# A change to a kernel

A Trainium2 kernel in raw Bass. Each change is traced through the code before it is run; then its result is given, and at the end why.

## The inputs

From the reference program:

~~~python
kernel_name = 'mk_prb_d2_jaxref_r4_bc7f5e'
~~~

The reference program's inputs, by name, type and shape:

~~~text
L0_attn_x: float32 [16, 512, 256]
L0_attn_Wq: float32 [256, 1024]
L0_attn_Wk: float32 [256, 256]
L0_attn_Wv: float32 [256, 256]
L0_attn_Wo: float32 [1024, 256]
L0_attn_polarity_direction: float32 [16]
L0_attn_gtp_gamma: float32 [16]
L0_ffn_g1: float32 [256]
L0_ffn_w_qkv: float32 [256, 768]
L0_ffn_w_o: float32 [256, 256]
L0_ffn_g2: float32 [256]
L0_ffn_w_router: float32 [256, 8]
L0_ffn_w1: float32 [8, 256, 512]
L0_ffn_w2: float32 [8, 512, 256]
L1_attn_w_qkv: float32 [768, 256]
L1_attn_w_out: float32 [256, 256]
L1_attn_b_out: float32 [256]
L1_ffn_W_r: float32 [256, 256]
L1_ffn_W_k: float32 [256, 256]
L1_ffn_W_v: float32 [256, 256]
L1_ffn_mu_r: float32 [256]
L1_ffn_mu_k: float32 [256]
~~~

## The kernel

This version passes the check below. Parts that the changes do not touch are left out, as marked.

~~~python
from contextlib import ExitStack
import concourse.bass as bass
from concourse import mybir
F32 = mybir.dt.float32
BF16 = mybir.dt.bfloat16
F16 = mybir.dt.float16
I32 = mybir.dt.int32
U32 = mybir.dt.uint32
ALU = mybir.AluOpType
ACT = mybir.ActivationFunctionType
AX = mybir.AxisListType
P = 128
B, T, D = 16, 512, 256
NT = T // P
NC = D // P
HS, DS = 16, 16
# ... lines 17 to 30 left out
QUERY = "hhhmml"
KEY = "hmlhmh"
class Room:
    pass
def wait(eng, sem, n):
    if n > 0:
        eng.wait_ge(sem, n)
class Attention:
# ... lines 39 to 52 left out
        self.out_copied = sem(name + "_out_copied")
        self.out_ready = sem(name + "_out_ready")
    def at(self, u):
# ... lines 56 to 58 left out
def pe_attention(pe, nc, A, R, scores, value, between):
    U, H, rows = A.units, A.H, A.rows
    lag = LOOK + 2
    for n in range(U + lag + H):
# ... lines 63 to 66 left out
        if 0 <= q < U // H:
# ... lines 68 to 74 left out
            part = -(-nt // H)
# ... lines 76 to 147 left out
class SmallSetup:
    QUERY = "hhhmml"
    KEY = "hmlhmh"
# ... lines 151 to 171 left out
    def rotate(self, dve, a):
        nc, w = self.nc, self.work[a]
        dve.wait_ge(self.s.product, 4 * a + 4)
        nc.vector.tensor_tensor(w[0], w[0], w[2], ALU.subtract).then_inc(self.s.rot_ready, 1)
        nc.vector.tensor_tensor(w[1], w[1], w[3], ALU.add).then_inc(self.s.rot_ready, 1)
    def high(self, act, a):
        for e in range(2):
            act.wait_ge(self.s.rot_ready, 2 * a + e + 1)
            self.nc.scalar.copy(self.R.parts[2 * a + e][:, 0, :], self.work[a][e]).then_inc(self.s.high_done, 1)
    def rest(self, dve, a):
        for e in range(2):
            dve.wait_ge(self.s.high_done, 2 * a + e + 1)
            self.nc.vector.tensor_tensor(self.work[a][2 + e], self.work[a][e], self.R.parts[2 * a + e][:, 0, :], ALU.subtract).then_inc(self.s.rest_ready, 1)
    def mid(self, act, a):
        for e in range(2):
            act.wait_ge(self.s.rest_ready, 2 * a + e + 1)
            self.nc.scalar.copy(self.R.parts[2 * a + e][:, 1, :], self.work[a][2 + e]).then_inc(self.s.mid_done, 1)
# ... lines 189 to 227 left out
class SmallAttention:
# ... lines 229 to 242 left out
        self.out_copied = sem(name + "_out_copied")
# ... lines 244 to 247 left out
    def at(self, u):
# ... lines 249 to 258 left out
def pe_small_attention(pe, nc, A, R, at_end=None, bank_free=None):
    H = A.H
    for n in range(A.units + SPREAD_LAG + 3):
# ... lines 262 to 293 left out
        if 0 <= q < A.quads:
# ... lines 295 to 300 left out
            part = -(-nt // H)
# ... lines 302 to 365 left out
def pool_small_attention(pool, nc, A, R, between=None):
    for q in range(A.quads):
        m = R.neg_max[:, q * A.H:(q + 1) * A.H]
        rest = R.sums[:, q * A.H:(q + 1) * A.H]
# ... lines 370 to 382 left out
    R.bank = [ps(f"bank{i}", [P, 512], F32) for i in range(8)]
    R.S, R.PT, R.OT, R.SPREAD = R.bank[0:BANKS], R.bank[4:6], R.bank[6], R.bank[7]
# ... lines 385 to 388 left out
    R.sums = sb("sums", [P, 256], F32)
# ... lines 390 to 396 left out
    R.w_qkv = sb("w_qkv", [P, NC, 3 * D], F32)
    R.w_o = sb("w_o", [P, 4, D], F32)
# ... lines 399 to 427 left out
def layer0(nc, a, x1_d, xf_d, gt_d, K):
    ctx = ExitStack()
    with ctx:
        def sb(name, shape, dt):
            return ctx.enter_context(nc.sbuf_tensor("l0_" + name, shape, dt))
        def ps(name, shape, dt):
            return ctx.enter_context(nc.psum_tensor("l0_" + name, shape, dt))
# ... lines 435 to 440 left out
        R.ident, R.ident_b, R.minus_half = K.ident, K.ident_b, K.minus_half
# ... lines 442 to 458 left out
        xnT = sb("xnT", [P, NC, T], F32)
# ... lines 460 to 466 left out
        R.outT = sb("outT", [P, 8, T], F32)
# ... lines 468 to 630 left out
        def sum_up(dve):
            for t in range(NT):
                dve.wait_ge(s.out0_ready, 2 * (t // 2) + 2)
                nc.vector.tensor_tensor(xp[:, t, :], R.bank[6 + t // 2][:, (t % 2) * D:(t % 2 + 1) * D], xp[:, t, :], ALU.add).then_inc(s.sum_ready, 1)
# ... lines 635 to 914 left out
def experts(nc, a, x1_d, xf_d, gt_d, K):
    ctx = ExitStack()
    with ctx:
        def sb(name, shape, dt):
            return ctx.enter_context(nc.sbuf_tensor("moe_" + name, shape, dt))
# ... lines 920 to 924 left out
        bank = [ctx.enter_context(nc.psum_tensor(f"moe_bank{i}", [P, 512], F32)) for i in range(8)]
        ident = K.ident
# ... lines 927 to 936 left out
        before = sb("before", [P, P], F32)
# ... lines 938 to 942 left out
        count = sb("count", [P, 1], F32)
# ... lines 944 to 946 left out
        rest = sb("rest", [P, NT, P], F32)
# ... lines 948 to 969 left out
        counted, totals, turned, spread = sem("counted"), sem("totals"), sem("turned"), sem("spread")
# ... lines 971 to 1186 left out
                    choose(NT * C)
            nc.all_engine_barrier(sems_to_clear=range(lo, hi))
class Ring:
    def __init__(self, banks, ready, free):
# ... lines 1191 to 1208 stand in the diff
    with ctx:
        def sb(name, shape, dt):
            return ctx.enter_context(nc.sbuf_tensor("l1_" + name, shape, dt))
        def ps(name, shape, dt):
            return ctx.enter_context(nc.psum_tensor("l1_" + name, shape, dt))
        numbers = []
        def sem(name):
            v = ctx.enter_context(nc.semaphore("l1_" + name))
            numbers.append(v.num)
            return v
# ... lines 1219 to 1225 stand in the diff
        pts = sb("pts", [P, 2, H, NT, P], F32)
        max_parts = sb("max_parts", [P, 2, P], BF16)
        neg_max = sb("neg_max", [P, 2 * UNITS], F32)
        max_rest = sb("max_rest", [P, 2, H], F32)
        recip = sb("recip", [P, 2, NT * H], F32)
        wide = sb("wide", [P, 2, T], F32)
        vpad = [sb(f"vpad{k}", [P, NT, HS, 32], F32) for k in range(2)]
        qs = [sb(f"qs{k}", [P, HS, T], BF16) for k in range(2)]
        ks = [sb(f"ks{k}", [P, HS, T], BF16) for k in range(2)]
        outT = sb("outT", [P, 4, T], F32)
        cos = sb("cos", [P, T], F32)
        sin = sb("sin", [P, T], F32)
        w_qkv = sb("w_qkv", [P, NC, 3 * D], F32)
        w_o = sb("w_o", [P, 4, D], F32)
        w_rkv = sb("w_rkv", [P, 3, NC, D], F32)
        mu = sb("mu", [P, 2, NC], F32)
        one_mu = sb("one_mu", [P, 2, NC], F32)
# ... lines 1243 to 1245 left out
        total = [sb(f"total{k}", [P, NT, D], F32) for k in range(2)]
# ... lines 1247 to 1251 left out
        xnT = sb("xnT", [P, NC, T + 1], F32)
        mixT = sb("mixT", [P, 2, NC, T], F32)
        prevT = sb("prevT", [P, 2, NC, T], F32)
# ... lines 1255 to 1258 left out
        s.scores_ready, s.max_ready, s.split, s.max_turned, s.max_placed, s.t_ready, s.exp_ready, s.pv_ready, s.out_copied = (
            sem(n) for n in ("scores_ready", "max_ready", "split", "max_turned", "max_placed", "t_ready", "exp_ready", "pv_ready", "out_copied"))
        s.w_ready = sem("w_ready")
        W = Ring(bank[6:8], s.w_ready, [sem("w_free0"), sem("w_free1")])
# ... lines 1263 to 1266 left out
        s.stacked = [sem("stacked0"), sem("stacked1")]
        s.prev_ready, s.mix_ready, s.key_done, s.gate_done, s.summed, s.total_ready = (
            sem(n) for n in ("prev_ready", "mix_ready", "key_done", "gate_done", "summed", "total_ready"))
        s.widened = sem("widened")
        s.stored = [sem("stored0"), sem("stored1")]
        lo, hi = K.sem_range(numbers)
        FIRST, LAST = -2 * UNITS, B * UNITS + 32
        LN_STEPS = 3 * NT + 1
        def at(u):
            return u // UNITS, u % UNITS // (NT * H), u // H % NT, u % H
        def there(c):
            return 0 <= c < B
        with nc.Block() as block:
            @block.sync
            def _(sp):
                sp.wait_ge(s.setup, 1)
                v = a["w_out"].rearrange("(g i d) n -> i d g n", g=4, i=4)
                for i in range(4):
                    sp.dma_start(w_o[32 * i:32 * i + DS, :, :], v[i]).then_inc(s.loaded, 16)
                sp.dma_start(w_qkv[:, :, :], a["w_qkv1"].rearrange("(c p) n -> p c n", p=P)).then_inc(s.loaded, 16)
                for k, n in enumerate(("W_r", "W_k", "W_v")):
                    sp.dma_start(w_rkv[:, k, :, :], a[n].rearrange("(c p) n -> p c n", p=P)).then_inc(s.loaded, 16)
# ... lines 1289 to 1295 left out
            def _(pool):
                nc.gpsimd.memset(w_o[:, :, :], 0.0).then_inc(s.setup, 1)
# ... lines 1298 to 1318 left out
        with nc.Block() as block:
            @block.tensor
            def _(pe):
# ... lines 1322 to 1333 left out
                def turned_scores(u):
                    b, g, qt, i = at(u)
# ... lines 1336 to 1343 left out
                def values_of(q):
                    b, g, qt, _ = at(q * H)
                    pe.wait_ge(s.exp_ready, (q + 1) * H)
                    if qt == 0:
                        wait(pe, s.out_copied, q // NT)
                    if q % QUADS == 0:
                        for half in range(2):
                            pe.wait_ge(*W.emptied(("v", b, half)))
                    for j in range(NT):
                        for i in range(H):
# ... lines 1354 to 1433 stand in the diff
                    if 0 <= n < B * UNITS:
                        scores(n)
                    q = n - (H - 1) - TURN
                    if q % H == 0 and 0 <= q < B * UNITS:
                        turn(q // H)
                    u = n - LT
                    if 0 <= u < B * UNITS:
                        turned_scores(u)
                    q = n - LT - PV
                    if q % H == 0 and 0 <= q < B * UNITS:
# ... lines 1444 to 1482 stand in the diff
                    dve.wait_ge(s.scores_ready, n + 1)
                    nc.vector.tensor_reduce(neg_max[:, n % (2 * UNITS):n % (2 * UNITS) + 1], S[n % SB][:, :], AX.X, ALU.max,
                                            negate=True).then_inc(s.max_ready, 1)
                def products(c, k):
# ... lines 1487 to 1490 left out
                    key = ("qk", c, k)
                    dve.wait_ge(s.w_ready, W.count(key))
                    nc.vector.tensor_tensor(w[e][:, :], W.bank(key)[:, :], cos[:, :], ALU.mult)
                    nc.vector.tensor_tensor(w[3 - e][:, :], W.bank(key)[:, :], sin[:, :], ALU.mult).then_inc(W.emptied(key)[0], 1)
                def mix(c, k, d):
                    dve.wait_ge(s.prev_ready, 4 * c + 2 * (1 - k) + d + 1)
                    nc.vector.scalar_tensor_tensor(mixT[:, k, d, :], xnT[:, d, 1:T + 1], mu[:, k, d:d + 1], prevT[:, k, d, :],
                                                   ALU.mult, ALU.add).then_inc(s.mix_ready, 1)
                def reciprocals(b, g):
                    key = ("sums", b, g)
                    dve.wait_ge(s.w_ready, W.count(key))
                    nc.vector.reciprocal(recip[:, g % 2, :], W.bank(key)[:, DS::32]).then_inc(W.emptied(key)[0], 1)
                def normalize(b, g):
                    key = ("spread", b, g)
                    dve.wait_ge(s.w_ready, W.count(key))
                    nc.vector.tensor_tensor(outT[:, g, :], outT[:, g, :], W.bank(key)[:, :], ALU.mult).then_inc(W.emptied(key)[0], 1)
                def add_out(b, half):
                    key = ("out", b, half)
                    to = total[b % 2][:, 2 * half:2 * half + 2, :]
                    dve.wait_ge(s.w_ready, W.count(key))
                    dve.wait_ge(s.total_ready, 2 * b + half + 1)
                    nc.vector.tensor_tensor(to, W.bank(key)[:, :].rearrange("p (t d) -> p t d", t=2), to, ALU.add).then_inc(W.emptied(key)[0], 1)
                def gate_values(c, half):
                    key = ("val", c, half)
                    dve.wait_ge(s.w_ready, W.count(key))
                    dve.wait_ge(s.gate_done, 2 * c + half + 1)
                    g = gate[:, 2 * half:2 * half + 2, :]
                    nc.vector.tensor_tensor(g, W.bank(key)[:, :].rearrange("p (t d) -> p t d", t=2), g, ALU.mult).then_inc(W.emptied(key)[0], 1)
                def statistics(c, t):
                    if t == 0:
                        dve.wait_ge(s.x_loaded[c % 2], 16 * (c // 2 + 1))
                    nc.vector.bn_stats(stats[:, t, :], x[c % 2][:, t, :]).then_inc(s.ln, 1)
# ... lines 1523 to 1529 left out
                def centre(c, t):
                    dve.wait_ge(s.pow_done, c + 1)
                    if t == 0 and c > 0:
                        dve.wait_ge(s.w_ready, W.count(("xT", c - 1, 1)))
                    nc.vector.tensor_scalar(xn[:, t, :], x[c % 2][:, t, :], moments[:, t, 0:1], rstd[:, t:t + 1],
                                            ALU.subtract, ALU.mult).then_inc(s.ln, 1)
                def copy_xT(c):
                    key = ("xT", c, 1)
                    dve.wait_ge(s.w_ready, W.count(key))
                    wait(dve, s.prev_ready, 4 * c)
                    nc.vector.tensor_copy(xnT[:, 1, 1:T + 1], W.bank(key)[:, :]).then_inc(W.emptied(key)[0], 1)
                for n in range(FIRST, LAST):
                    f, r = n // UNITS, n % UNITS
                    c = f + 1
# ... lines 1544 to 1587 stand in the diff
                def place(q):
                    b, g, qt, _ = at(q * H)
                    act.wait_ge(s.max_turned, q + 1)
                    nc.scalar.copy(qs[b % 2][96:128, g * H:(g + 1) * H, qt * P:(qt + 1) * P],
                                   MAXT[96:128, 0:P // 2].bitcast(BF16).unsqueeze(1).to_broadcast([32, H, P])).then_inc(s.max_placed, 1)
                def exponentials(u):
                    q = u // H
                    act.wait_ge(s.t_ready, u + 1)
                    wait(act, s.pv_ready, q - 1)
                    nc.scalar.activation(pts[:, q % 2, u % H, :, :], TB[u % 2][:, :].rearrange("p (j q) -> p j q", j=NT),
                                         ACT.Exp, scale=DS ** -0.5).then_inc(s.exp_ready, 1)
                def copy_out(b, g):
                    act.wait_ge(s.pv_ready, QUADS * b + NT * (g + 1))
                    if b > 0:
                        act.wait_ge(s.w_ready, W.count(("out", b - 1, 1)))
                    nc.scalar.copy(outT[:, g, :], OT[:, :]).then_inc(s.out_copied, 1)
                def high(c, k):
                    act.wait_ge(s.rot_ready, 4 * c + k + 1)
                    if k == 0 and c > 0:
                        act.wait_ge(s.stacked[(c - 1) % 2], 16 * 24 * ((c - 1) // 2 + 1))
                    nc.scalar.copy(parts[k][:, 0, :], turned[k // 2][k % 2][:, :]).then_inc(s.high_done, 1)
                def mid(c, k):
                    act.wait_ge(s.rest_ready, 4 * c + k + 1)
                    nc.scalar.copy(parts[k][:, 1, :], turned[k // 2][2 + k % 2][:, :]).then_inc(s.mid_done, 1)
                def copy_v(c, half):
                    key = ("v", c, half)
                    act.wait_ge(s.w_ready, W.count(key))
                    wait(act, s.pv_ready, QUADS * (c - 1))
                    nc.scalar.copy(vpad[c % 2][:, 2 * half:2 * half + 2, :, 0:DS],
                                   W.bank(key)[:, :].rearrange("p (t h d) -> p t h d", t=2, h=HS)).then_inc(W.emptied(key)[0], 1)
                def previous(c, k, d):
                    act.wait_ge(*W.emptied(("xT", c, d)))
                    wait(act, s.key_done, 2 * c)
                    if c > 0:
                        act.wait_ge(s.w_ready, W.count(("val", c - 1, 1)))
                    nc.scalar.activation(prevT[:, k, d, :], xnT[:, d, 0:T], ACT.Copy, scale=one_mu[:, k, d:d + 1]).then_inc(s.prev_ready, 1)
                def relu(c, k):
                    key = ("key", c, k)
                    act.wait_ge(s.w_ready, W.count(key))
                    act.wait_ge(s.mix_ready, 4 * c + 4)
                    nc.scalar.activation(prevT[:, 0, k, :], W.bank(key)[:, :], ACT.Relu).then_inc(W.emptied(key)[0], 1)
                def tanh(c, half):
                    key = ("rec", c, half)
                    act.wait_ge(s.w_ready, W.count(key))
                    wait(act, s.summed, 2 * (c - 1) + 2)
                    nc.scalar.activation(gate[:, 2 * half:2 * half + 2, :], W.bank(key)[:, :].rearrange("p (t d) -> p t d", t=2),
                                         ACT.Tanh, scale=0.5).then_inc(W.emptied(key)[0], 1)
                def copy_xT(c):
                    key = ("xT", c, 0)
                    act.wait_ge(s.w_ready, W.count(key))
                    wait(act, s.mix_ready, 4 * c)
                    nc.scalar.copy(xnT[:, 0, 1:T + 1], W.bank(key)[:, :]).then_inc(W.emptied(key)[0], 1)
                for n in range(FIRST, LAST):
                    f, r = n // UNITS, n % UNITS
                    c = f + 1
                    q = n - (H - 1) - TURN
                    if q % H == 0 and 0 <= q < B * UNITS:
                        place(q // H)
                    u = n - LT
                    if 0 <= u < B * UNITS:
                        exponentials(u)
                    if there(f - 1) and r == 13:
                        copy_out(f - 1, 3)
# ... lines 1651 to 1673 stand in the diff
                def split(q):
                    b = q // QUADS
                    k = (b % 2) * UNITS + q % QUADS * H
                    m = neg_max[:, k:k + H]
                    rest = max_rest[:, q % 2, :]
                    to = max_parts[:, q % 2, 96:96 + 3 * H].rearrange("p (i n) -> p n i", n=3)
                    pool.wait_ge(s.max_ready, (q + 1) * H)
                    wait(pool, s.max_turned, q - 1)
                    nc.gpsimd.tensor_copy(to[:, 0, :], m).then_inc(s.split, 1)
                    pool.wait_ge(s.split, 4 * q + 1)
                    nc.gpsimd.tensor_tensor(rest, m, to[:, 0, :], ALU.subtract).then_inc(s.split, 1)
                    pool.wait_ge(s.split, 4 * q + 2)
                    nc.gpsimd.tensor_copy(to[:, 1, :], rest).then_inc(s.split, 1)
                    pool.wait_ge(s.split, 4 * q + 3)
                    nc.gpsimd.tensor_tensor(to[:, 2, :], rest, to[:, 1, :], ALU.subtract).then_inc(s.split, 1)
                def rotate(c, a2):
                    w = turned[a2]
                    for e in range(2):
                        pool.wait_ge(*W.emptied(("qk", c, 2 * a2 + e)))
                    nc.gpsimd.tensor_tensor(w[0][:, :], w[0][:, :], w[2][:, :], ALU.subtract).then_inc(s.rot_ready, 1)
                    nc.gpsimd.tensor_tensor(w[1][:, :], w[1][:, :], w[3][:, :], ALU.add).then_inc(s.rot_ready, 1)
                def rest(c, a2):
                    w = turned[a2]
                    for e in range(2):
                        pool.wait_ge(s.high_done, 4 * c + 2 * a2 + e + 1)
                        nc.gpsimd.tensor_tensor(w[2 + e][:, :], w[e][:, :], parts[2 * a2 + e][:, 0, :], ALU.subtract).then_inc(s.rest_ready, 1)
# ... lines 1700 to 1704 left out
                def widen(b, g):
                    pool.wait_ge(*W.emptied(("sums", b, g)))
                    nc.gpsimd.tensor_copy(wide[:, g % 2, :].rearrange("p (u d) -> p u d", d=32),
                                          recip[:, g % 2, :].unsqueeze(2).to_broadcast([P, NT * H, 32])).then_inc(s.widened, 1)
                def square(c, k):
                    pool.wait_ge(*W.emptied(("key", c, k)))
                    nc.gpsimd.tensor_tensor(prevT[:, 1, k, :], prevT[:, 0, k, :], prevT[:, 0, k, :], ALU.mult).then_inc(s.key_done, 1)
                def sigmoid(c, half):
                    g = gate[:, 2 * half:2 * half + 2, :]
                    pool.wait_ge(*W.emptied(("rec", c, half)))
                    nc.gpsimd.tensor_scalar(g, g, 0.5, 0.5, ALU.mult, ALU.add).then_inc(s.gate_done, 1)
                def sum_up(c, half):
                    to = total[c % 2][:, 2 * half:2 * half + 2, :]
                    pool.wait_ge(*W.emptied(("val", c, half)))
                    if c > 1:
                        pool.wait_ge(s.stored[c % 2], 16 * (c // 2))
                    nc.gpsimd.tensor_tensor(to, gate[:, 2 * half:2 * half + 2, :], x[c % 2][:, 2 * half:2 * half + 2, :], ALU.add).then_inc(s.summed, 1)
                def add_bias(c, half):
                    to = total[c % 2][:, 2 * half:2 * half + 2, :]
                    pool.wait_ge(s.summed, 2 * c + half + 1)
                    nc.gpsimd.tensor_tensor(to, to, b_out[:, :].unsqueeze(1).to_broadcast([P, 2, D]), ALU.add).then_inc(s.total_ready, 1)
                for n in range(FIRST, LAST):
                    f, r = n // UNITS, n % UNITS
                    c = f + 1
                    q = n - (H - 1)
# ... lines 1730 to 1763 stand in the diff
            def _(sp):
                def load_x(c):
                    wait(sp, s.summed, 2 * (c - 1))
                    sp.dma_start(x[c % 2][:, :, :], x1_d[c * T:(c + 1) * T, :].rearrange("(t p) d -> p t d", p=P)).then_inc(s.x_loaded[c % 2], 16)
                def stack(c, part, side):
                    done = (s.high_done, s.mid_done, s.low_done)[part]
                    to, order = ((qs, QUERY), (ks, KEY))[side]
                    for e in range(2):
                        sp.wait_ge(done, 4 * c + 2 * side + e + 1)
                        for slot in range(6):
                            if order[slot] == "hml"[part]:
                                row = DS * slot + DS // 2 * e
                                sp.dma_start(to[c % 2][row:row + DS // 2, :, :], parts[2 * side + e][:, part, :]).then_inc(s.stacked[c % 2], 16)
                def store(b):
                    for half in range(2):
                        sp.wait_ge(*W.emptied(("out", b, half)))
                    sp.dma_start(out_d[b:b + 1].rearrange("b (t p) d -> p (b t) d", p=P), total[b % 2][:, :, :]).then_inc(s.stored[b % 2], 16)
# ... lines 1781 to 1793 stand in the diff
                sp.wait_ge(s.stored[1], 16 * (B // 2))
def two_layers(nc, a, out_d):
    x1_d = nc.dram_tensor("x1", (B * T + CAP, D), F32).ap()
    xf_d = nc.dram_tensor("xf", (B, T, D), F32).ap()
    gt_d = nc.dram_tensor("gt", (E, B * T), F32).ap()
    ctx = ExitStack()
    with ctx:
        ident = ctx.enter_context(nc.sbuf_tensor("ident", [P, P], F32))
# ... lines 1802 to 1807 left out
        K = Room()
        K.gathered, K.added = gathered, added
        K.ident, K.ident_b, K.scratch, K.minus_half = ident, ident_b, scratch, minus_half
# ... lines 1811 to 1846 left out
def pairs_apart(w, interleaved):
    import numpy as np
    qk = w[:, 0:2 * D]
    if interleaved:
        qk = qk.reshape(D, 2, HS, DS // 2, 2).transpose(0, 1, 4, 3, 2)
    else:
        qk = qk.reshape(D, 2, HS, 2, DS // 2).transpose(0, 1, 3, 4, 2)
# ... lines 1854 to 1884 left out
~~~

## The check

Each version is built for the chip and then run in the instruction-level simulator with its race detector on. The run must end, and the outputs must be finite and agree with the reference within bounds. A version can fail by a data race, a semaphore race, a deadlock, NaN or inf, wrong values, a read of memory that it has not written, or a refusal by the build. The simulator fills memory that was never written with NaN and refuses most reads of bytes that still belong to an earlier tile.

## Change 1, to the kernel above

~~~diff
--- before.py
+++ after.py
@@ -1191,18 +1191,21 @@
         self.banks, self.ready, self.free = banks, ready, free
         self.filled = [0] * len(banks)
         self.total = 0
-        self.at = {}
+        self.at, self.order = {}, {}
     def take(self, key, k):
-        self.at[key] = (k, self.filled[k], self.total)
+        self.at[key] = (k, self.filled[k])
         self.filled[k] += 1
+        return self.banks[k], self.free[k], self.filled[k] - 1
+    def full(self, key, last):
         self.total += 1
-        return self.banks[k], self.free[k], self.filled[k] - 1
+        self.order[key] = self.total
+        last.then_inc(self.ready, 1)
     def bank(self, key):
         return self.banks[self.at[key][0]]
     def count(self, key):
-        return self.at[key][2] + 1
+        return self.order[key]
     def emptied(self, key):
-        k, n, _ = self.at[key]
+        k, n = self.at[key]
         return self.free[k], n + 1
 def layer1(nc, a, x1_d, out_d, K):
     ctx = ExitStack()
@@ -1219,7 +1222,7 @@
         H, QUADS = 4, HS * NT // 4
         UNITS = HS * NT
         SB = 2
-        TURN, LT, PV = 3, 11, 5
+        TURN, LT, PV = 4, 11, 5
         ident, ident_b, minus_half = K.ident, K.ident_b, K.minus_half
         bank = [ps(f"bank{i}", [P, 512], F32) for i in range(8)]
         S, TB, OT, MAXT = bank[0:2], bank[2:4], bank[4], bank[5]
@@ -1354,80 +1357,89 @@
                             m = nc.tensor.matmul(OT[32 * i:32 * (i + 1), qt * P:(qt + 1) * P], vpad[b % 2][:, j, g * H + i, :], pts[:, q % 2, i, j, :],
                                                  start=j == 0, stop=j == NT - 1)
                     m.then_inc(s.pv_ready, 1)
-                def fill_xT(c, half):
+                def fill_xT(c, half, k):
                     pe.wait_ge(s.ln, LN_STEPS * (c + 1))
-                    to, free, n = W.take(("xT", c, half), pe_next())
+                    to, free, n = W.take(("xT", c, half), k)
                     wait(pe, free, n)
                     for t in range(NT):
                         m = nc.tensor.transpose(to[:, t * P:(t + 1) * P], xn[:, t, half * P:(half + 1) * P], ident[:, :])
-                    m.then_inc(s.w_ready, 1)
-                def fill_qk(c, k):
-                    if k == 0:
-                        for d in range(NC):
-                            pe.wait_ge(*W.emptied(("xT", c, d)))
-                    to, free, n = W.take(("qk", c, k), pe_next())
-                    wait(pe, free, n)
+                    W.full(("xT", c, half), m)
+                def fill_qk(c, j, d, k):
+                    if d == 0:
+                        if j == 0:
+                            for half in range(NC):
+                                pe.wait_ge(*W.emptied(("xT", c, half)))
+                        _, free, n = W.take(("qk", c, j), k)
+                        wait(pe, free, n)
+                    m = nc.tensor.matmul(W.bank(("qk", c, j))[:, :], w_qkv[:, d, j * P:(j + 1) * P], xnT[:, d, 1:T + 1], start=d == 0, stop=d == NC - 1)
+                    if d == NC - 1:
+                        W.full(("qk", c, j), m)
+                def fill_v(c, t, k):
+                    key = ("v", c, t // 2)
+                    if t % 2 == 0:
+                        _, free, n = W.take(key, k)
+                        wait(pe, free, n)
                     for d in range(NC):
-                        m = nc.tensor.matmul(to[:, :], w_qkv[:, d, k * P:(k + 1) * P], xnT[:, d, 1:T + 1], start=d == 0, stop=d == NC - 1)
-                    m.then_inc(s.w_ready, 1)
-                def fill_v(c, half):
-                    to, free, n = W.take(("v", c, half), pe_next())
-                    wait(pe, free, n)
-                    for t in (2 * half, 2 * half + 1):
-                        for d in range(NC):
-                            m = nc.tensor.matmul(to[:, (t % 2) * D:(t % 2 + 1) * D], xnT[:, d, 1 + t * P:1 + (t + 1) * P], w_qkv[:, d, 2 * D:3 * D],
-                                                 start=d == 0, stop=d == NC - 1)
-                    m.then_inc(s.w_ready, 1)
-                def fill_key(c, k):
-                    pe.wait_ge(s.mix_ready, 4 * c + 2)
-                    to, free, n = W.take(("key", c, k), pe_next())
-                    wait(pe, free, n)
+                        m = nc.tensor.matmul(W.bank(key)[:, (t % 2) * D:(t % 2 + 1) * D], xnT[:, d, 1 + t * P:1 + (t + 1) * P], w_qkv[:, d, 2 * D:3 * D],
+                                             start=d == 0, stop=d == NC - 1)
+                    if t % 2:
+                        W.full(key, m)
+                def fill_key(c, j, d, k):
+                    key = ("key", c, j)
+                    if d == 0:
+                        pe.wait_ge(s.mix_ready, 4 * c + 2)
+                        _, free, n = W.take(key, k)
+                        wait(pe, free, n)
+                    m = nc.tensor.matmul(W.bank(key)[:, :], w_rkv[:, 1, d, j * P:(j + 1) * P], mixT[:, 1, d, :], start=d == 0, stop=d == NC - 1)
+                    if d == NC - 1:
+                        W.full(key, m)
+                def fill_rec(c, t, k):
+                    key = ("rec", c, t // 2)
+                    if t % 2 == 0:
+                        pe.wait_ge(s.mix_ready, 4 * c + 4)
+                        _, free, n = W.take(key, k)
+                        wait(pe, free, n)
                     for d in range(NC):
-                        m = nc.tensor.matmul(to[:, :], w_rkv[:, 1, d, k * P:(k + 1) * P], mixT[:, 1, d, :], start=d == 0, stop=d == NC - 1)
-                    m.then_inc(s.w_ready, 1)
-                def fill_rec(c, half):
-                    pe.wait_ge(s.mix_ready, 4 * c + 4)
-                    to, free, n = W.take(("rec", c, half), pe_next())
-                    wait(pe, free, n)
-                    for t in (2 * half, 2 * half + 1):
-                        for d in range(NC):
-                            m = nc.tensor.matmul(to[:, (t % 2) * D:(t % 2 + 1) * D], mixT[:, 0, d, t * P:(t + 1) * P], w_rkv[:, 0, d, :],
-                                                 start=d == 0, stop=d == NC - 1)
-                    m.then_inc(s.w_ready, 1)
-                def fill_val(c, half):
-                    pe.wait_ge(s.key_done, 2 * c + 2)
-                    to, free, n = W.take(("val", c, half), pe_next())
-                    wait(pe, free, n)
-                    for t in (2 * half, 2 * half + 1):
-                        for d in range(NC):
-                            m = nc.tensor.matmul(to[:, (t % 2) * D:(t % 2 + 1) * D], prevT[:, 1, d, t * P:(t + 1) * P], w_rkv[:, 2, d, :],
-                                                 start=d == 0, stop=d == NC - 1)
-                    m.then_inc(s.w_ready, 1)
-                def fill_sums(b, g):
+                        m = nc.tensor.matmul(W.bank(key)[:, (t % 2) * D:(t % 2 + 1) * D], mixT[:, 0, d, t * P:(t + 1) * P], w_rkv[:, 0, d, :],
+                                             start=d == 0, stop=d == NC - 1)
+                    if t % 2:
+                        W.full(key, m)
+                def fill_val(c, t, k):
+                    key = ("val", c, t // 2)
+                    if t % 2 == 0:
+                        pe.wait_ge(s.key_done, 2 * c + 2)
+                        _, free, n = W.take(key, k)
+                        wait(pe, free, n)
+                    for d in range(NC):
+                        m = nc.tensor.matmul(W.bank(key)[:, (t % 2) * D:(t % 2 + 1) * D], prevT[:, 1, d, t * P:(t + 1) * P], w_rkv[:, 2, d, :],
+                                             start=d == 0, stop=d == NC - 1)
+                    if t % 2:
+                        W.full(key, m)
+                def fill_sums(b, g, k):
                     pe.wait_ge(s.out_copied, NT * b + g + 1)
-                    to, free, n = W.take(("sums", b, g), pe_next())
+                    to, free, n = W.take(("sums", b, g), k)
                     wait(pe, free, n)
                     for t in range(NT):
                         m = nc.tensor.transpose(to[:, t * P:(t + 1) * P], outT[:, g, t * P:(t + 1) * P], ident[:, :])
-                    m.then_inc(s.w_ready, 1)
-                def fill_spread(b, g):
+                    W.full(("sums", b, g), m)
+                def fill_spread(b, g, k):
                     pe.wait_ge(s.widened, NT * b + g + 1)
-                    to, free, n = W.take(("spread", b, g), pe_next())
+                    to, free, n = W.take(("spread", b, g), k)
                     wait(pe, free, n)
                     for t in range(NT):
                         m = nc.tensor.transpose(to[:, t * P:(t + 1) * P], wide[:, g % 2, t * P:(t + 1) * P], ident[:, :])
-                    m.then_inc(s.w_ready, 1)
-                def fill_out(b, half):
-                    for g in range(4):
-                        pe.wait_ge(*W.emptied(("spread", b, g)))
-                    to, free, n = W.take(("out", b, half), pe_next())
-                    wait(pe, free, n)
-                    for t in (2 * half, 2 * half + 1):
+                    W.full(("spread", b, g), m)
+                def fill_out(b, t, side, k):
+                    key = ("out", b, t // 2)
+                    if t % 2 == 0 and side == 0:
                         for g in range(4):
-                            m = nc.tensor.matmul(to[:, (t % 2) * D:(t % 2 + 1) * D], outT[:, g, t * P:(t + 1) * P], w_o[:, g, :], start=g == 0, stop=g == 3)
-                    m.then_inc(s.w_ready, 1)
-                def pe_next():
-                    return W.total % 2
+                            pe.wait_ge(*W.emptied(("spread", b, g)))
+                        _, free, n = W.take(key, k)
+                        wait(pe, free, n)
+                    for g in (2 * side, 2 * side + 1):
+                        m = nc.tensor.matmul(W.bank(key)[:, (t % 2) * D:(t % 2 + 1) * D], outT[:, g, t * P:(t + 1) * P], w_o[:, g, :], start=g == 0, stop=g == 3)
+                    if t % 2 and side:
+                        W.full(key, m)
                 for n in range(FIRST, LAST):
                     f, r = n // UNITS, n % UNITS
                     c = f + 1
@@ -1444,39 +1456,57 @@
                         values_of(q // H)
                     if there(f - 1):
                         if r == 2:
-                            fill_spread(f - 1, 2)
-                        if r == 15:
-                            fill_sums(f - 1, 3)
+                            fill_spread(f - 1, 2, 0)
+                        if r == 14:
+                            fill_sums(f - 1, 3, 1)
                         if r == 18:
-                            fill_spread(f - 1, 3)
-                        if r in (20, 22):
-                            fill_out(f - 1, (r - 20) // 2)
+                            fill_spread(f - 1, 3, 1)
+                        if r in (23, 26):
+                            fill_out(f - 1, (r - 23) // 3, 0, 0)
+                        if r in (25, 27):
+                            fill_out(f - 1, (r - 25) // 2, 1, 0)
+                        if r in (29, 33):
+                            fill_out(f - 1, 2 + (r - 29) // 4, 0, 1)
+                        if r in (31, 35):
+                            fill_out(f - 1, 2 + (r - 31) // 4, 1, 1)
                     if there(f):
-                        if r in (31, 47, 63):
-                            fill_sums(f, (r - 31) // 16)
-                        if r in (34, 50):
-                            fill_spread(f, (r - 34) // 16)
+                        if r == 30:
+                            fill_sums(f, 0, 0)
+                        if r == 34:
+                            fill_spread(f, 0, 0)
+                        if r == 46:
+                            fill_sums(f, 1, 0)
+                        if r == 50:
+                            fill_spread(f, 1, 1)
+                        if r == 62:
+                            fill_sums(f, 2, 0)
                     if there(c):
-                        if r == 0:
-                            fill_qk(c, 0)
-                        if r == 4:
-                            fill_qk(c, 1)
-                        if r == 6:
-                            fill_qk(c, 2)
-                        if r == 8:
-                            fill_qk(c, 3)
-                        if r in (12, 14):
-                            fill_v(c, (r - 12) // 2)
-                        if r in (24, 26):
-                            fill_key(c, (r - 24) // 2)
-                        if r == 28:
-                            fill_rec(c, 0)
-                        if r == 36:
-                            fill_rec(c, 1)
-                        if r in (40, 43):
-                            fill_val(c, (r - 40) // 3)
-                    if there(c + 1) and r in (53, 56):
-                        fill_xT(c + 1, (r - 53) // 3)
+                        if r in (1, 3):
+                            fill_qk(c, 0, (r - 1) // 2, 1)
+                        if r in (5, 6):
+                            fill_qk(c, 1, r - 5, 0)
+                        if r in (9, 10):
+                            fill_qk(c, 2, r - 9, 1)
+                        if r in (11, 13):
+                            fill_qk(c, 3, (r - 11) // 2, 0)
+                        if r in (17, 19):
+                            fill_v(c, (r - 17) // 2, 0)
+                        if r in (21, 22):
+                            fill_v(c, r - 19, 1)
+                        if r in (37, 38):
+                            fill_key(c, 0, r - 37, 0)
+                        if r in (39, 41):
+                            fill_key(c, 1, (r - 39) // 2, 1)
+                        if r in (42, 43):
+                            fill_rec(c, r - 42, 0)
+                        if r in (45, 47):
+                            fill_rec(c, 2 + (r - 45) // 2, 1)
+                        if r in (49, 51):
+                            fill_val(c, (r - 49) // 2, 0)
+                        if r in (53, 54):
+                            fill_val(c, r - 51, 1)
+                    if there(c + 1) and r in (57, 58):
+                        fill_xT(c + 1, r - 57, r - 57)
             @block.vector
             def _(dve):
                 def row_max(n):
@@ -1544,44 +1574,42 @@
                     if 0 <= n < B * UNITS:
                         row_max(n)
                     if there(f - 1):
-                        if r == 0:
-                            reciprocals(f - 1, 2)
                         if r == 3:
                             normalize(f - 1, 2)
-                        if r == 16:
+                        if r == 15:
                             reciprocals(f - 1, 3)
                         if r == 19:
                             normalize(f - 1, 3)
-                        if r in (21, 23):
-                            add_out(f - 1, (r - 21) // 2)
+                        if r in (28, 36):
+                            add_out(f - 1, (r - 28) // 8)
                     if there(f):
-                        if r in (32, 48):
-                            reciprocals(f, (r - 32) // 16)
+                        if r in (31, 47, 63):
+                            reciprocals(f, (r - 31) // 16)
                         if r in (35, 51):
                             normalize(f, (r - 35) // 16)
                     if there(c):
-                        if r == 1:
+                        if r == 4:
                             products(c, 0)
-                        if r == 5:
+                        if r == 7:
                             products(c, 1)
-                        if r == 7:
+                        if r == 11:
                             products(c, 2)
-                        if r == 9:
+                        if r == 14:
                             products(c, 3)
-                        if r in (10, 11):
-                            mix(c, 1, r - 10)
-                        if r in (12, 13):
-                            mix(c, 0, r - 12)
-                        if r in (41, 44):
-                            gate_values(c, (r - 41) // 3)
+                        if r in (21, 23):
+                            mix(c, 1, (r - 21) // 2)
+                        if r in (25, 27):
+                            mix(c, 0, (r - 25) // 2)
+                        if r in (52, 55):
+                            gate_values(c, (r - 52) // 3)
                     if there(c + 1):
-                        if 24 < r < 29:
-                            statistics(c + 1, r - 25)
-                        if r == 29:
+                        if r in (29, 30, 32, 33):
+                            statistics(c + 1, (29, 30, 32, 33).index(r))
+                        if r == 37:
                             variance(c + 1)
-                        if 35 < r < 40:
-                            centre(c + 1, r - 36)
-                        if r == 57:
+                        if r in (40, 41, 43, 44):
+                            centre(c + 1, (40, 41, 43, 44).index(r))
+                        if r == 59:
                             copy_xT(c + 1)
             @block.scalar
             def _(act):
@@ -1651,23 +1679,25 @@
                     if there(f) and r in (29, 45, 61):
                         copy_out(f, (r - 29) // 16)
                     if there(c):
-                        if 1 < r < 6:
-                            previous(c, 1 - (r - 2) // 2, r % 2)
-                        if r in (8, 9):
-                            high(c, r - 8)
+                        if r in (4, 6, 8, 10):
+                            previous(c, 1 - (r - 4) // 4, (r - 4) // 2 % 2)
                         if r in (11, 12):
-                            high(c, r - 9)
-                        if r in (14, 16):
-                            copy_v(c, (r - 14) // 2)
-                        if r in (15, 17):
-                            mid(c, (r - 15) // 2)
-                        if r in (18, 19):
+                            high(c, r - 11)
+                        if r in (16, 17):
                             mid(c, r - 16)
-                        if r in (25, 27):
-                            relu(c, (r - 25) // 2)
-                        if r in (30, 37):
-                            tanh(c, (r - 30) // 7)
-                    if there(c + 1) and r == 54:
+                        if r == 20:
+                            copy_v(c, 0)
+                        if r in (21, 22):
+                            high(c, r - 19)
+                        if r == 23:
+                            copy_v(c, 1)
+                        if r in (25, 26):
+                            mid(c, r - 23)
+                        if r in (39, 42):
+                            relu(c, (r - 39) // 3)
+                        if r in (44, 48):
+                            tanh(c, (r - 44) // 4)
+                    if there(c + 1) and r == 58:
                         copy_xT(c + 1)
             @block.gpsimd
             def _(pool):
@@ -1730,34 +1760,34 @@
                     if q % H == 0 and 0 <= q < B * UNITS:
                         split(q // H)
                     if there(f - 1):
-                        if r == 1:
+                        if r == 0:
                             widen(f - 1, 2)
+                        if r == 16:
+                            widen(f - 1, 3)
+                    if there(f) and r in (32, 48):
+                        widen(f, (r - 32) // 16)
+                    if there(c):
+                        if r == 8:
+                            rotate(c, 0)
+                        if r == 13:
+                            rest(c, 0)
                         if r == 17:
-                            widen(f - 1, 3)
-                    if there(f) and r in (33, 49):
-                        widen(f, (r - 33) // 16)
-                    if there(c):
-                        if r == 6:
-                            rotate(c, 0)
-                        if r == 10:
                             rotate(c, 1)
-                        if r == 12:
-                            rest(c, 0)
-                        if r == 14:
-                            rest(c, 1)
                         if r == 18:
                             low(c, 0)
-                        if r == 20:
+                        if r == 23:
+                            rest(c, 1)
+                        if r == 27:
                             low(c, 1)
-                        if r in (26, 28):
-                            square(c, (r - 26) // 2)
-                        if r in (32, 38):
-                            sigmoid(c, (r - 32) // 6)
-                        if r in (45, 47):
-                            sum_up(c, (r - 45) // 2)
-                        if r in (49, 50):
-                            add_bias(c, r - 49)
-                    if there(c + 1) and r == 30:
+                        if r in (40, 43):
+                            square(c, (r - 40) // 3)
+                        if r in (45, 49):
+                            sigmoid(c, (r - 45) // 4)
+                        if r in (53, 56):
+                            sum_up(c, (r - 53) // 3)
+                        if r in (54, 57):
+                            add_bias(c, (r - 54) // 3)
+                    if there(c + 1) and r == 38:
                         pool.wait_ge(s.ln, LN_STEPS * (c + 1) + 2 * NT + 1)
                         nc.gpsimd.tensor_tensor(rstd[:, :], var[:, :], minus_half[:, :], ALU.pow).then_inc(s.pow_done, 1)
             @block.sync
@@ -1781,13 +1811,13 @@
                 load_x(0)
                 for f in range(-1, B + 1):
                     c = f + 1
+                    if there(c + 1):
+                        load_x(c + 1)
                     if there(c):
                         wait(sp, s.t_ready, UNITS * (c - 1))
-                        for part in range(3):
-                            for side in range(2):
+                        for side in range(2):
+                            for part in range(3):
                                 stack(c, part, side)
-                    if there(c + 1):
-                        load_x(c + 1)
                     if there(f - 1):
                         store(f - 1)
                 sp.wait_ge(s.stored[0], 16 * (B // 2))
~~~

### Trace

1. Hunks in order.
- `Ring`: the ready number moves from `take` to a new `full`, which also issues `then_inc(self.ready, 1)`; `at` becomes a pair and `order` is new.
- `TURN` goes from 3 to 4.
- PE fills: each takes an explicit bank index `k` (0 or 1, PSUM banks 6 and 7); `qk`, `v`, `key`, `rec`, `val` and `out` are cut into parts.
- PE schedule: new `r` values for every fill.
- DVE schedule: `reciprocals`, `normalize`, `add_out`, `products`, `mix`, `gate_values`, `statistics`, `variance`, `centre`, `copy_xT` move.
- ACT schedule: `previous`, `high`, `mid`, `copy_v`, `relu`, `tanh`, `copy_xT` move. The `copy_out` line `r in (29, 45, 61)` is context and stays.
- Pool schedule: `widen`, `rotate`, `rest`, `low`, `square`, `sigmoid`, `sum_up`, `add_bias` and the `pow` move.
- SP: `load_x(c + 1)` goes before the stacking, and stacking loops side first.

2. `Ring`. Does `order` match the number of increments of `w_ready`? `full` adds one to `total` and puts one increment on the last matmul. The Trainium skill's TensorE page says matmuls complete in program order, so `w_ready` reaches `order[key]` exactly when that fill ends. Consumers call `count` while their blocks are traced, after the PE block has filled the dictionary. The numbering is sound for every key whose `full` is traced.

3. Do two fills overlap in one bank? Bank 6 (k=0) per frame: spread 2 at r=2, qk1 at 5 and 6, qk3 at 11 and 13, v0 at 17 and 19, out half 0 at 23, 25, 26, 27, sums 0 at 30, spread 0 at 34, key0 at 37 and 38, rec0 at 42 and 43, sums 1 at 46, val0 at 49 and 51, xT0 at 57, sums 2 at 62. Bank 7 (k=1): qk0 at 1 and 3, qk2 at 9 and 10, sums 3 at 14, spread 3 at 18, v1 at 21 and 22, out half 1 at 29, 31, 33, 35, key1 at 39 and 41, rec1 at 45 and 47, spread 1 at 50, val1 at 53 and 54, xT1 at 58. No interval holds another. Each take waits `free >= n`, so uses of one bank are strictly sequential.

4. Does a split accumulation lose its partial sum? The PSUM page of the Trainium skill says a first matmul clears the written-bits of the whole bank over the quadrants. For `out` half 0 the order is t=0 side 0 (23), t=0 side 1 (25), t=1 side 0 (26), t=1 side 1 (27). The second column half starts only after the first has all four g terms, so nothing is overwritten. `qk` and `key` hold one group per bank. These close.

5. `TURN` = 4: `turn(q)` and `place(q)` sit at n = 4q+7, and `turned_scores(4q)` at n = 4q+11, still later. Both engines use the same constant. Closed.

6. Now the consumers of `out`. `copy_out(b, g)` on ACT has `if b > 0: act.wait_ge(s.w_ready, W.count(("out", b - 1, 1)))`, and for g=0 it is issued in frame f=b at r=29. Where is `("out", b-1, 1)` full? `fill_out(f - 1, 2 + (r - 31) // 4, 1, 1)` at r=35 gives t=3, side 1, so the `full` comes in frame f=b at PE step r=35. Can PE get from r=29 to r=35 without `copy_out(b, 0)`?

7. Take b=1, frame f=1 (n = 64 to 127). At r=29 PE issues t=2 side 0 and takes bank 7. At r=30, `fill_sums(f, 0, 0)` begins with `pe.wait_ge(s.out_copied, NT * b + g + 1)`, which is 4·1+0+1 = 5. By then ACT has done `copy_out(0, 0..2)` in frame 0 and `copy_out(0, 3)` at r=13 of frame 1, so `out_copied` is 4. The fifth increment is `copy_out(1, 0)`, at ACT r=29, and it waits `w_ready >= order[("out", 0, 1)]`. That number is reached only by the matmul at PE r=35, behind the wait at r=30 in the same stream. Later `full` calls are behind it too, so no other increment can lift `w_ready`. PE waits for ACT and ACT waits for PE. In the former schedule `out` half 1 was filled at r=22, before r=29, so no cycle stood there.

8. Could b=0 escape and hide this? For b=0 the wait is skipped by `if b > 0`, so frame 0 goes through; frame 1 always meets the cycle, on every schedule.

9. The tail, as a second place. `FIRST, LAST = -2 * UNITS, B * UNITS + 32` is not in the diff, so in frame f=16 r ends at 31. `fill_out(15, 3, ...)` at r=33 and 35 and `add_out(15, 1)` at r=36 are never traced. `store(15)` on SP still does `sp.wait_ge(*W.emptied(("out", b, half)))` for half 1; the key exists because the take was traced at r=29, so the build raises no key error, and that count never comes. This is an independent hang.

10. Could a race or a build error come before frame 1 ends? `load_x(c+1)` waits `summed >= 2c`, so both halves of batch c−1, the last readers of `x[(c+1)%2]`, are done. `stack` waits on counts in the order ACT and Pool produce them: `high` 0 and 1 at r=11 and 12, `mid` at 16 and 17, `low(c, 0)` at 18, then `high` 2 and 3 at 21 and 22. `rotate(c, 0)` at r=8 follows `products` 0 and 1 at r=4 and 7; `rotate(c, 1)` at r=17 follows r=11 and 14. The guards inside `products` and `low` are left out.

11. The `xnT` overwrite by `copy_xT(c+1)` waits a fill placed after all `qk` and `v` reads on PE, plus `mix_ready` on ACT and `prev_ready` on DVE. `relu` waits `mix_ready >= 4c+4` before overwriting `prevT[:, 0]`. `recip[:, g % 2]` is rewritten for g=2 only after `sums(b, 2)`, which PE issues behind the `widened` wait of `spread(b, 0)`. No race appears in the printed lines.

12. Weighing: the cycle of PE r=30 and ACT r=29 in frame 1 is certain and is met first; the missing tail work is certain but would come much later. Both are waits that never end. The forecast is a deadlock.

Verdict before the run: it deadlocks (chance of passing: 2 in 100).

### Result

The version deadlocked.

~~~text
DeadlockException: Deadlock detected!
simulate(): machine quiescent with 16 timeline(s) still parked — deadlock:
  core 0 I-20254: parked on SemWait { wait: SyncWait { sync_type: semaphore, id: 203, ant_name: Some("l1_scores_ready"), wait_mode: sem_ge_imm, wait_value: Some(96), wait_reg: None }, receive_overhead_ns: 7 }
  core 0 I-23538: parked on SemWait { wait: SyncWait { sync_type: semaphore, id: 212, ant_name: Some("l1_w_ready"), wait_mode: sem_ge_imm, wait_value: Some(48), wait_reg: None }, receive_overhead_ns: 8 }
  core 0 I-28047: parked on SemWait { wait: SyncWait { sync_type: semaphore, id: 204, ant_name: Some("l1_max_ready"), wait_mode: sem_ge_imm, wait_value: Some(96), wait_reg: None }, receive_overhead_ns: 8 }
[cut]
~~~

## Trying a fix

Steps 7 and 9 hold. I-23538 waits `l1_w_ready` for 48, the number of `("out", 0, 1)`; `l1_scores_ready` and `l1_max_ready` at 96 follow from PE stopped at r=30. The rest is cut. Half 1 must fill by r=29 and be added before the tail ends.

~~~diff
--- before.py
+++ after.py
@@ -1466,8 +1466,8 @@
                         if r in (25, 27):
                             fill_out(f - 1, (r - 25) // 2, 1, 0)
-                        if r in (29, 33):
-                            fill_out(f - 1, 2 + (r - 29) // 4, 0, 1)
-                        if r in (31, 35):
-                            fill_out(f - 1, 2 + (r - 31) // 4, 1, 1)
+                        if r in (26, 28):
+                            fill_out(f - 1, 2 + (r - 26) // 2, 0, 1)
+                        if r in (27, 29):
+                            fill_out(f - 1, 2 + (r - 27) // 2, 1, 1)
                     if there(f):
                         if r == 30:
@@ -1581,6 +1581,6 @@
                         if r == 19:
                             normalize(f - 1, 3)
-                        if r in (28, 36):
-                            add_out(f - 1, (r - 28) // 8)
+                        if r in (28, 31):
+                            add_out(f - 1, (r - 28) // 3)
                     if there(f):
                         if r in (31, 47, 63):
~~~

`("out", 0, 1)` becomes number 46, issued at PE r=29 ahead of `fill_sums`, so `copy_out(1, 0)` can run. Its bank 7 was released by `copy_v(c, 1)` at r=23 and is next taken at r=39. Both halves now fit under r=31 in frame 16. The columns of a bank still fill one after another. The risk is a left-out guard in `products`, `low` or `scores` that only later frames exercise; the printed waits give no cycle. Chance of passing: 87 in 100.

The patched version passed the check.

The run confirms the cure (not run on a chip): both halves' fills and adds complete, the tail included. It gives up half 1's wider spacing; r=26 and r=27 now carry a piece of each half. "Half 1 must fill by r=29" is too strict, because the `there(f - 1)` block precedes `fill_sums` at r=30 too. "Both halves now fit under r=31" is off by one: `add_out` stands at r=31. Neither hunk was tested alone.

## Why change 1 failed

A stream must issue the last read of a buffer before it waits for the copy that overwrites that buffer. The wait in `copy_out` protects a real overwrite of `outT`. Before the change it closed no cycle, because `out` was filled by r=22. A helper call placed at or past `LAST` is never traced, so its increment never comes. The code's own waits form the cycle, so a chip would hang too (not run).

The trace in hindsight. The forecast of a deadlock was right; steps 6 and 7 decided it. Step 1 overstates what moves: the `spread` fills keep r = 2, 18, 34 and 50, `normalize` keeps 3, 19, 35 and 51, and `low(c, 0)` keeps 18, all as before. The later steps use the right values, so the forecast does not suffer.

Step 9's second hang is real by the code but was not reached. The patched version does not have it, because its last fill is at r=29 and its last `add_out` at r=31, inside the unchanged `B * UNITS + 32`. Step 10 left the guards inside `products` and `low` open as unprinted; the failing run stops too early to settle them, and the patched version completes with their schedule unchanged.

To carry over. When a rescheduling moves the last read of a buffer later, list the waits that guard that buffer's next overwrite, and check that the stream doing the read does not first wait for that overwrite. Check also that the loop's end still reaches the moved steps.
